# A change to a kernel

A Trainium2 kernel in raw Bass. Each change is traced through the code before it is run; then its result is given, and at the end why.

## The inputs

From the reference program:

~~~python
kernel_name = 'mk_dlrm_tower_d1_rec_r8_b3b4ac'
~~~

The reference program's inputs, by name, type and shape:

~~~text
dense_ctx: float32 [512, 16]
ids: int32 [512, 40]
tbl_0: float32 [1000, 32]
tbl_1: float32 [125000, 32]
tbl_2: float32 [1250, 32]
tbl_3: float32 [1000, 32]
tbl_4: float32 [12500, 32]
tbl_5: float32 [1000, 32]
tbl_6: float32 [125000, 32]
tbl_7: float32 [12500, 32]
tbl_8: float32 [1250, 32]
tbl_9: float32 [125000, 32]
tbl_10: float32 [1250, 32]
tbl_11: float32 [1250, 32]
tbl_12: float32 [1250, 32]
tbl_13: float32 [1000, 32]
tbl_14: float32 [1000, 32]
tbl_15: float32 [12500, 32]
tbl_16: float32 [1250, 32]
tbl_17: float32 [1250, 32]
tbl_18: float32 [1250, 32]
tbl_19: float32 [1250, 32]
tbl_20: float32 [1250, 32]
tbl_21: float32 [12500, 32]
tbl_22: float32 [1250, 32]
tbl_23: float32 [12500, 32]
tbl_24: float32 [1250, 32]
tbl_25: float32 [1000, 32]
tbl_26: float32 [1250, 32]
tbl_27: float32 [1000, 32]
tbl_28: float32 [12500, 32]
tbl_29: float32 [1250, 32]
tbl_30: float32 [125000, 32]
tbl_31: float32 [125000, 32]
tbl_32: float32 [12500, 32]
tbl_33: float32 [1250, 32]
tbl_34: float32 [1250, 32]
tbl_35: float32 [1000, 32]
tbl_36: float32 [1250, 32]
tbl_37: float32 [1000, 32]
tbl_38: float32 [12500, 32]
tbl_39: float32 [1250, 32]
W_top1: float32 [32, 512]
b_top1: float32 [512]
W_top2: float32 [512, 256]
b_top2: float32 [256]
W_top3: float32 [256, 1]
L0_rec_W: float32 [780, 32, 32]
L0_rec_dense_w: float32 [780, 16]
L0_rec_dense_b: float32 [16]
L0_rec_gamma: float32 [16]
L0_rec_beta: float32 [16]
~~~

## The kernel

This version passes the check below.

~~~python
import numpy as np
import concourse.bass as bass
from concourse import mybir
from contextlib import ExitStack
B, F, E, D = 512, 40, 32, 16
CTX = 16
N1, N2 = 512, 256
LN_EPS = 0.001
P = 128
BT = B // P
R = P // E
G = F // R
ROWS_OF = [sum(range(1, j + 1)) for j in range(G)]
NBR = G * (G + 1) // 2
HALVES = 2
BH = B // HALVES
TH = BH // P
CR = 4
NC = -(-NBR // CR)
RAW = 4
PRODS = 3
LAG = 2
RING = 6
XT = 4
HIGH_BITS = 0xFFFFF000
def build(nc, ids, tables, w_nat, w_dense, dense_b, gamma, beta, ctx_in, w1, b1, w2, b2, w3,
          ident_in, sel_in, out):
    fp32, f32r, i32, u32 = mybir.dt.float32, mybir.dt.float32r, mybir.dt.int32, mybir.dt.uint32
    ALU, ACT, AX = mybir.AluOpType, mybir.ActivationFunctionType, mybir.AxisListType
    with ExitStack() as ctx:
        def sb(name, shape, dt=fp32):
            return ctx.enter_context(nc.sbuf_tensor(name, shape, dt))
        def psum(name, shape, dt=fp32):
            return ctx.enter_context(nc.psum_tensor(name, shape, dt))
        def sem(name):
            return ctx.enter_context(nc.semaphore(name))
        w_stack = sb("w_stack", [P, R, NBR, P], f32r)
        x_stack = sb("x_stack", [P, G, R, BH], f32r)
        xT = sb("xT", [P, XT, BH])
        emb = sb("emb", [P, RING, TH, R, E])
        emb_high = sb("emb_high", [P, TH, R, E])
        emb_parts = sb("emb_parts", [P, TH, R, 2, E], f32r)
        wd_sb = sb("wd_sb", [P, NBR * R, D])
        prod = sb("prod", [P, PRODS, R, BH])
        ids_sb = sb("ids_sb", [P, F, BT], i32)
        ident_r = sb("ident_r", [P, P], f32r)
        spread = sb("spread", [P, 4 * R + 2, E], f32r)
        ident_raw = emb_high[:].rearrange("p t r e -> p (t r e)")[:, 0:P]
        ident = ident_r[:].bitcast(fp32)
        early = sb("early", [P, (RAW + 2) * CR * P])
        w_raw = early[:, 0:RAW * CR * P].rearrange("p (u c) -> p u c", u=RAW)
        w_high = early[:, RAW * CR * P:].rearrange("p (u c) -> p u c", u=2)
        w_parts = x_stack[:, G - 2:G].rearrange("p j q b -> p (j q b)").rearrange("p (s u c) -> p s u c", s=2, u=2)
        w_high_r, w_low_r = w_parts[:, 0], w_parts[:, 1]
        w2_sb = early[:, 0:N1 // P * N2].rearrange("p (k n) -> p k n", n=N2)
        a1_first = early[:, N1 // P * N2:N1 // P * (N2 + BH)].rearrange("p (k b) -> p k b", b=BH)
        a2 = early[:, N1 // P * (N2 + BH):N1 // P * (N2 + BH) + N2 // P * BH].rearrange("p (k b) -> p k b", b=BH)
        a1 = [a1_first, prod[:, 0]]
        y_sb = prod[0:1, 1, 0:HALVES, :]
        hT = early[:, 5 * CR * P:5 * CR * P + BH]
        catT = early[0:D + CTX, 5 * CR * P + BH:5 * CR * P + 2 * BH]
        w1_sb = sb("w1_sb", [D + CTX, N1])
        sel = sb("sel", [P, D])
        db_sb = sb("db_sb", [P, 1])
        gcol = sb("gcol", [D + CTX, 1])
        bcol = sb("bcol", [D + CTX, 1])
        b1_sb = sb("b1_sb", [P, N1 // P])
        b2_sb = sb("b2_sb", [P, N2 // P])
        w3_sb = sb("w3_sb", [P, N2 // P])
        h_sb = sb("h_sb", [P, TH, D])
        sq = sb("sq", [P, TH, D])
        var = sb("var", [P, TH])
        std = sb("std", [P, TH])
        rstd = sb("rstd", [P, TH])
        eps = sb("eps", [P, 1])
        cat = sb("cat", [P, BT, D + CTX])
        t_ps = [psum(f"t_ps{i}", [P, R, BH]) for i in range(2)]
        hT_ps = psum("hT_ps", [P, HALVES, BH])
        x_ps = [psum(f"x_ps{i}", [P, 2, BH]) for i in range(2)]
        top_ps = psum("top_ps", [P, BH])
        ids_in = sem("ids_in")
        gathered = [sem(f"gathered{g}") for g in range(HALVES * G)]
        w_in = [sem(f"w_in{i}") for i in range(RAW)]
        w_high_ready = sem("w_high_ready")
        w_split = sem("w_split")
        w_high_kept = sem("w_high_kept")
        w_spread = sem("w_spread")
        w_kept = {e: sem(f"w_kept_{e}") for e in ("act", "dve")}
        ident_kept = sem("ident_kept")
        ident_in_sb = sem("ident_in_sb")
        consts_in = sem("consts_in")
        top_in = sem("top_in")
        memset_done = sem("memset_done")
        high_ready = sem("high_ready")
        x_split = sem("x_split")
        high_kept = sem("high_kept")
        turned = sem("turned")
        xT_kept = sem("xT_kept")
        spread_x = sem("spread_x")
        x_kept = sem("x_kept")
        t_ready = sem("t_ready")
        prod_ready = sem("prod_ready")
        summed = sem("summed")
        h_copied = sem("h_copied")
        centred_ready = sem("centred_ready")
        ln = sem("ln")
        var_ready = sem("var_ready")
        std_ready = sem("std_ready")
        cat_ready = sem("cat_ready")
        cat_turned = sem("cat_turned")
        catT_ready = sem("catT_ready")
        l1_ready = sem("l1_ready")
        a1_ready = sem("a1_ready")
        l2_ready = sem("l2_ready")
        a2_ready = sem("a2_ready")
        y_ready = sem("y_ready")
        y_kept = sem("y_kept")
        stored = sem("stored")
        block = ctx.enter_context(nc.Block())
        NG = HALVES * G
        NS = HALVES * NBR
        ORDER = [(half, J, I) for half in range(HALVES) for J in range(G) for I in range(J + 1)]
        FIRST = [ORDER.index((g // G, g % G, 0)) for g in range(NG)]
        LAST = [ORDER.index((g // G, g % G, g % G)) for g in range(NG)]
        HALF_END = [LAST[G - 1], LAST[NG - 1]]
        AHEAD = 3
        TURN_AT, SPLIT_AT, SPREAD_AT = {}, {}, {}
        for g in range(AHEAD, NG):
            waits = g > G + 2
            TURN_AT[g] = FIRST[g] - (0 if waits else 2)
            SPLIT_AT[g] = max(LAST[g] - 5, FIRST[g]) if waits else LAST[g] - 5
            SPREAD_AT[g] = SPLIT_AT[g] + 1
        def groups_at(steps, s):
            return [g for g in range(AHEAD, NG) if s == steps[g]]
        def split_after_chunk(c):
            return [g for g in range(AHEAD) if c == 4 * (g + 1)]
        def spread_after_chunk(c):
            return [g for g in range(AHEAD) if c == min(4 * (g + 1) + 1, NC - 1)]
        KEPT = 4
        def chunk_rows(c):
            return min(CR, NBR - c * CR)
        def copier(c, q):
            return "act" if q < 2 or (q == 2 and c % 2 == 0) else "dve"
        def copied(engine, c, q):
            return sum(copier(*x) == engine for x in ((d, p) for d in range(c + 1) for p in range(R)) if x <= (c, q))
        def w_bank(q):
            return t_ps[q // 2][:, 2 * (q % 2):2 * (q % 2) + 2, :].rearrange("p a b -> p (a b)")
        def keep_spread(c, engine, copy):
            for q in range(R):
                if copier(c, q) == engine:
                    cols = chunk_rows(c) * P
                    copy(w_stack[:, q, c * CR:c * CR + chunk_rows(c), :].rearrange("p k c -> p (k c)"),
                         w_bank(q)[:, 0:cols], R * c + q + 1)
        CONSTS = 16 * R
        TOP = 16 * 10
        def blocks(I, J):
            return R if I < J else R - 1
        LN = 3
        PAUSE, EVERY = 20, 4
        L1, L2 = N1 // P, N2 // P
        NORMALISE = [("sums",), ("center",), ("variance",), ("scale",), ("turn",)]
        LAYER1 = [("layer1", c) for c in range(L1)]
        LAYER2 = [("layer2", c, k) for c in range(L2) for k in range(L1)]
        PIECES_AFTER = {HALF_END[0] + LAG + n: piece for n, piece in enumerate(NORMALISE)}
        PIECES_AFTER |= {HALF_END[0] + LAG + len(NORMALISE) + PAUSE + EVERY * c: piece for c, piece in enumerate(LAYER1)}
        def pieces_after(s):
            return [PIECES_AFTER[s]] if s in PIECES_AFTER else []
        END = ([(1, "sums")] + [(0, *p) for p in LAYER2[:1]] + [(1, "center")] + [(0, *p) for p in LAYER2[1:2]] +
               [(1, "variance")] + [(0, *p) for p in LAYER2[2:5]] + [(1, "scale"), (1, "turn")] +
               [(0, *p) for p in LAYER2[5:]] + [(1, *p) for p in LAYER1] + [(0, "layer3")] +
               [(1, *p) for p in LAYER2] + [(1, "layer3")])
        def layer1_bank(half, c):
            return top_ps[:] if half == 0 else t_ps[c // 2][:, 2 * (c % 2), :]
        def y_bank(half):
            return hT_ps[0:1, 0, :] if half == 0 else top_ps[0:1, :]
        @block.sync
        def _(sp):
            sp.dma_start(ids_sb[:], ids).then_inc(ids_in, 16)
            sp.dma_start(ident_raw, ident_in).then_inc(ident_in_sb, 16)
            for c in range(NC):
                if c >= RAW:
                    sp.wait_ge(w_split, c - RAW + 1)
                sp.dma_start(w_raw[:, c % RAW, 0:chunk_rows(c) * P],
                             w_nat[:, c * CR * P:(c * CR + chunk_rows(c)) * P]).then_inc(w_in[c % RAW], 16)
            for j in range(R):
                sp.dma_start(wd_sb[j * E:(j + 1) * E].rearrange("p k d -> p (k d)"),
                             w_dense[j:j + 1, :].to_broadcast([E, NBR * R * D])).then_inc(consts_in, 16)
            sp.wait_ge(memset_done, 1)
            sp.wait_ge(w_split, NC)
            for dst, src in ((sel[:], sel_in), (db_sb[0:D], dense_b), (gcol[0:D], gamma),
                             (bcol[0:D], beta), (w1_sb[:], w1), (b1_sb[:], b1),
                             (w2_sb, w2.rearrange("(k p) n -> p k n", p=P)), (b2_sb[:], b2),
                             (w3_sb[:], w3),
                             (cat[:, :, D:], ctx_in.rearrange("(t p) c -> p t c", p=P))):
                sp.dma_start(dst, src).then_inc(top_in, 16)
            sp.wait_ge(y_kept, HALVES)
            sp.dma_start(out, y_sb.rearrange("p h b -> p (h b)")).then_inc(stored, 16)
            sp.wait_ge(stored, 16)
        @block.gpsimd
        def _(pool):
            pool.wait_ge(ids_in, 16)
            for g in range(NG):
                half, J = divmod(g, G)
                if g >= RING:
                    pool.wait_ge(x_split, g - RING + 1)
                    pool.wait_ge(turned, g - RING + 1)
                for t in range(TH):
                    for r in range(R):
                        f = J * R + r
                        pool.indirect_dma_start(
                            emb[:, g % RING, t, r, :], None, tables[f],
                            bass.IndirectOffsetOnAxis(ap=ids_sb[:, f, half * TH + t:half * TH + t + 1], axis=0),
                        ).then_inc(gathered[g], 16)
        @block.scalar
        def _(act):
            def keep_high(g):
                act.wait_ge(high_ready, g + 1)
                if g >= 1:
                    act.wait_ge(spread_x, g)
                act.activation(emb_parts[:, :, :, 0, :], emb_high[:], ACT.Copy).then_inc(high_kept, 1)
            def keep_parts(g):
                act.wait_ge(spread_x, g + 1)
                for u in range(2):
                    for place in range(2):
                        act.activation(x_stack[place * 2 * E:(place + 1) * 2 * E, g % G, u::2, :],
                                       x_ps[0][u * 2 * E:(u + 1) * 2 * E], ACT.Copy).then_inc(x_kept, 1)
            def keep_xT(g):
                act.wait_ge(turned, g + 1)
                if g >= XT:
                    act.wait_ge(prod_ready, LAST[g - XT] + 1)
                act.activation(xT[:, g % XT, :], x_ps[1][:, 0, :], ACT.Copy).then_inc(xT_kept, 1)
            def top(half, piece, c=0, k=0):
                if piece == "variance":
                    act.wait_ge(var_ready, half + 1)
                    act.activation(std[:], var[:], ACT.Sqrt, bias=eps[:], scale=1.0 / D).then_inc(std_ready, 1)
                if piece == "turn":
                    act.wait_ge(cat_turned, half + 1)
                    if half == 0:
                        act.wait_ge(top_in, TOP)
                    act.activation(catT, top_ps[0:D + CTX, :], ACT.Identity, bias=bcol[:],
                                   scale=gcol[:]).then_inc(catT_ready, 1)
                if piece == "layer1":
                    act.wait_ge(l1_ready, L1 * half + c + 1)
                    act.activation(a1[half][:, c, :], layer1_bank(half, c), ACT.Relu, bias=b1_sb[:, c:c + 1]).then_inc(a1_ready, 1)
                if piece == "layer2" and k == L1 - 1:
                    act.wait_ge(l2_ready, L2 * half + c + 1)
                    act.activation(a2[:, c, :], x_ps[c][:, 0, :], ACT.Relu, bias=b2_sb[:, c:c + 1]).then_inc(a2_ready, 1)
                if piece == "layer3":
                    act.wait_ge(y_ready, half + 1)
                    act.activation(y_sb[:, half, :], y_bank(half), ACT.Copy).then_inc(y_kept, 1)
            act.wait_ge(memset_done, 1)
            act.activation(std[:, 0:1], eps[:], ACT.Sqrt)
            act.wait_ge(ident_in_sb, 16)
            act.activation(ident_r[:], ident_raw, ACT.Copy).then_inc(ident_kept, 1)
            for q in range(R):
                rows = slice(q * E, (q + 1) * E)
                act.activation(spread[rows, 4 * q + 2:4 * q + 4, :], ident_raw[rows, rows].unsqueeze(1).to_broadcast([E, 2, E]),
                               ACT.Copy).then_inc(ident_kept, 1)
            def keep_w_high(c):
                act.wait_ge(w_high_ready, c + 1)
                if c >= 2:
                    act.wait_ge(w_spread, R * (c - 1))
                cols = slice(0, chunk_rows(c) * P)
                act.activation(w_high_r[:, c % 2, cols], w_high[:, c % 2, cols], ACT.Copy).then_inc(w_high_kept, 1)
            def copy_w(dst, src, spread_count):
                act.wait_ge(w_spread, spread_count)
                act.activation(dst, src, ACT.Copy).then_inc(w_kept["act"], 1)
            keep_w_high(0)
            for c in range(NC):
                if c + 1 < NC:
                    keep_w_high(c + 1)
                keep_spread(c, "act", copy_w)
                for g in spread_after_chunk(c):
                    keep_xT(g)
                    keep_parts(g)
                for g in split_after_chunk(c):
                    keep_high(g)
            for s in range(NS):
                for g in groups_at(TURN_AT, s):
                    keep_xT(g)
                for g in groups_at(SPREAD_AT, s):
                    keep_parts(g)
                for g in groups_at(SPLIT_AT, s):
                    keep_high(g)
                for piece in pieces_after(s):
                    top(0, *piece)
            for half, *piece in END:
                top(half, *piece)
        @block.vector
        def _(dve):
            def split_chunk(c):
                cols = slice(0, chunk_rows(c) * P)
                dve.wait_ge(w_in[c % RAW], 16 * (c // RAW + 1))
                if c >= 2:
                    dve.wait_ge(w_high_kept, c - 1)
                    dve.wait_ge(w_split, c - 1)
                dve.tensor_scalar(w_high[:, c % 2, cols].bitcast(u32), w_raw[:, c % RAW, cols].bitcast(u32),
                                  HIGH_BITS, None, ALU.bitwise_and).then_inc(w_high_ready, 1)
                dve.wait_ge(w_high_ready, c + 1)
                if c >= 2:
                    dve.wait_ge(w_spread, R * (c - 1))
                dve.tensor_tensor(w_low_r[:, c % 2, cols], w_raw[:, c % RAW, cols], w_high[:, c % 2, cols],
                                  ALU.subtract).then_inc(w_split, 1)
            def copy_w(dst, src, spread_count):
                dve.wait_ge(w_spread, spread_count)
                dve.tensor_copy(dst, src).then_inc(w_kept["dve"], 1)
            def split_group(g):
                dve.wait_ge(gathered[g], 16 * R * TH)
                if g >= 1:
                    dve.wait_ge(high_kept, g)
                    dve.wait_ge(x_split, g)
                    dve.wait_ge(spread_x, g)
                x = emb[:, g % RING].rearrange("p t r e -> p (t r) e")
                high = emb_high[:].rearrange("p t r e -> p (t r) e")
                parts = emb_parts[:].rearrange("p t r s e -> p (t r) s e")
                dve.tensor_scalar(high.bitcast(u32), x.bitcast(u32), HIGH_BITS, None,
                                  ALU.bitwise_and).then_inc(high_ready, 1)
                dve.wait_ge(high_ready, g + 1)
                dve.tensor_tensor(parts[:, :, 1, :], x, high, ALU.subtract).then_inc(x_split, 1)
            def top(half, piece, c=0, k=0):
                if piece == "sums":
                    dve.wait_ge(summed, HALF_END[half] + 1)
                    if half == 0:
                        dve.wait_ge(top_in, TOP)
                    dve.tensor_scalar(hT, hT_ps[:, half, :], db_sb[:], None, ALU.add).then_inc(h_copied, 1)
                if piece == "variance":
                    centred = top_ps[:, 0:TH * D].rearrange("p (t d) -> p t d", d=D)
                    dve.wait_ge(centred_ready, half + 1)
                    dve.tensor_copy(h_sb[:], centred).then_inc(ln, 1)
                    dve.wait_ge(ln, LN * half + 1)
                    dve.tensor_tensor(sq[:], h_sb[:], h_sb[:], ALU.mult).then_inc(ln, 1)
                    dve.wait_ge(ln, LN * half + 2)
                    dve.tensor_reduce(var[:], sq[:], AX.X, ALU.add).then_inc(var_ready, 1)
                if piece == "scale":
                    dve.wait_ge(std_ready, half + 1)
                    dve.reciprocal(rstd[:], std[:]).then_inc(ln, 1)
                    dve.wait_ge(ln, LN * half + LN)
                    dve.tensor_tensor(cat[:, half * TH:(half + 1) * TH, 0:D], h_sb[:],
                                      rstd[:].unsqueeze(2).to_broadcast([P, TH, D]), ALU.mult).then_inc(cat_ready, 1)
            dve.memset(spread[:].bitcast(fp32), 0.0)
            dve.memset(hT_ps[:], 0.0)
            dve.memset(db_sb[:], 0.0)
            dve.memset(gcol[:], 1.0)
            dve.memset(bcol[:], 0.0)
            dve.memset(eps[:], LN_EPS).then_inc(memset_done, 1)
            split_chunk(0)
            for c in range(NC):
                if c + 1 < NC:
                    split_chunk(c + 1)
                keep_spread(c, "dve", copy_w)
                for g in split_after_chunk(c):
                    split_group(g)
            for s, (half, J, I) in enumerate(ORDER):
                g = half * G + J
                for ahead in groups_at(SPLIT_AT, s):
                    split_group(ahead)
                dve.wait_ge(t_ready, s + 1)
                if I == 0:
                    dve.wait_ge(xT_kept, g + 1)
                if s >= PRODS:
                    dve.wait_ge(summed, s - PRODS + 1)
                n = blocks(I, J)
                dve.tensor_tensor(prod[:, s % PRODS, 0:n, :], t_ps[s % 2][:, 0:n, :],
                                  xT[:, g % XT:g % XT + 1, :].to_broadcast([P, n, BH]), ALU.mult).then_inc(prod_ready, 1)
                for piece in pieces_after(s):
                    top(0, *piece)
            for half, *piece in END:
                top(half, *piece)
        @block.tensor
        def _(pe):
            def turn(g):
                pe.wait_ge(gathered[g], 16 * R * TH)
                if g >= 1:
                    pe.wait_ge(xT_kept, g)
                for t in range(TH):
                    last = pe.transpose(x_ps[1][:, 0, t * P:(t + 1) * P],
                                        emb[:, g % RING, t].rearrange("p r e -> p (r e)"), ident)
                last.then_inc(turned, 1)
            def spread_parts(g):
                pe.wait_ge(x_split, g + 1)
                pe.wait_ge(high_kept, g + 1)
                if g >= 1:
                    pe.wait_ge(x_kept, KEPT * g)
                for t in range(TH):
                    for r in range(0, R, 2):
                        last = pe.matmul(x_ps[0][:, r // 2, t * P:(t + 1) * P],
                                         emb_parts[:, t, r:r + 2].rearrange("p r s e -> p (r s e)"),
                                         ident_r[:], start=True, stop=True)
                last.then_inc(spread_x, 1)
            def sum_step(s):
                half, J, I = ORDER[s]
                row = ROWS_OF[J] + I
                pe.wait_ge(prod_ready, s + 1)
                if s == HALF_END[0] + 1:
                    pe.wait_ge(h_copied, 1)
                for q in range(blocks(I, J)):
                    last = pe.matmul(hT_ps[q * E:q * E + D, half, :], wd_sb[:, row * R + q, :], prod[:, s % PRODS, q, :],
                                     start=row == (0 if q < R - 1 else 1), stop=row == (NBR - 1 if q < R - 1 else NBR - 2))
                last.then_inc(summed, 1)
            def top(half, piece, c=0, k=0):
                if piece == "center":
                    pe.wait_ge(h_copied, half + 1)
                    for t in range(TH):
                        last = pe.matmul(top_ps[:, t * D:(t + 1) * D], hT[:, t * P:(t + 1) * P], sel[:], start=True,
                                         stop=True)
                    last.then_inc(centred_ready, 1)
                if piece == "turn":
                    pe.wait_ge(cat_ready, half + 1)
                    for t in range(TH):
                        last = pe.transpose(top_ps[0:D + CTX, t * P:(t + 1) * P], cat[:, half * TH + t, :], ident)
                    last.then_inc(cat_turned, 1)
                if piece == "layer1":
                    if c == 0:
                        pe.wait_ge(catT_ready, half + 1)
                    elif half == 0:
                        pe.wait_ge(a1_ready, c)
                    pe.matmul(layer1_bank(half, c), w1_sb[:, c * P:(c + 1) * P], catT, start=True,
                              stop=True).then_inc(l1_ready, 1)
                if piece == "layer2":
                    if c == 0:
                        pe.wait_ge(a1_ready, L1 * half + k + 1)
                    if k == 0 and half > 0:
                        pe.wait_ge(a2_ready, c + 1)
                    last = pe.matmul(x_ps[c][:, 0, :], w2_sb[:, k, c * P:(c + 1) * P], a1[half][:, k, :],
                                     start=k == 0, stop=k == L1 - 1)
                    if k == L1 - 1:
                        last.then_inc(l2_ready, 1)
                if piece == "layer3":
                    for k in range(L2):
                        pe.wait_ge(a2_ready, L2 * half + k + 1)
                        last = pe.matmul(y_bank(half), w3_sb[:, k:k + 1], a2[:, k, :], start=k == 0,
                                         stop=k == L2 - 1)
                    last.then_inc(y_ready, 1)
            pe.wait_ge(ident_kept, 1 + R)
            for c in range(NC):
                cols = slice(0, chunk_rows(c) * P)
                pe.wait_ge(w_high_kept, c + 1)
                pe.wait_ge(w_split, c + 1)
                for q in range(R):
                    if c >= 1:
                        e = copier(c - 1, q)
                        pe.wait_ge(w_kept[e], copied(e, c - 1, q))
                    pe.matmul(w_bank(q)[:, cols], spread[:, 4 * q + 2:4 * q + 6, :].rearrange("p s e -> p (s e)"),
                              w_high_r[:, c % 2, cols], start=True, stop=False)
                    pe.matmul(w_bank(q)[:, cols], spread[:, 4 * q:4 * q + 4, :].rearrange("p s e -> p (s e)"),
                              w_low_r[:, c % 2, cols], start=False, stop=True).then_inc(w_spread, 1)
                for g in spread_after_chunk(c):
                    turn(g)
                    spread_parts(g)
            for e in w_kept:
                pe.wait_ge(w_kept[e], copied(e, NC - 1, R - 1))
            for s, (half, J, I) in enumerate(ORDER):
                for g in groups_at(TURN_AT, s):
                    turn(g)
                for g in groups_at(SPREAD_AT, s):
                    spread_parts(g)
                row = ROWS_OF[J] + I
                if I == J:
                    pe.wait_ge(x_kept, KEPT * (half * G + J + 1))
                if s >= 2:
                    pe.wait_ge(prod_ready, s - 1)
                for q in range(blocks(I, J)):
                    last = pe.matmul(t_ps[s % 2][:, q, :], w_stack[:, q, row, :], x_stack[:, I, q, :],
                                     start=True, stop=True)
                last.then_inc(t_ready, 1)
                if s == LAG:
                    pe.wait_ge(consts_in, CONSTS)
                if s >= LAG:
                    sum_step(s - LAG)
                for piece in pieces_after(s):
                    top(0, *piece)
            for s in range(NS - LAG, NS):
                sum_step(s)
            for half, *piece in END:
                top(half, *piece)
def kernel(**inputs):
    import concourse.bacc as bacc
    from concourse.bass_utils import run_bass_kernel_spmd
    a = {k: np.ascontiguousarray(v) for k, v in inputs.items()}
    arrays = {}
    arrays["ids"] = np.ascontiguousarray(a["ids"].reshape(BT, P, F).transpose(1, 2, 0))
    for f in range(F):
        arrays[f"tbl_{f}"] = a[f"tbl_{f}"]
    pair = np.full((F, F), -1)
    pair[np.triu_indices(F, 1)] = np.arange(F * (F - 1) // 2)
    w_nat = np.zeros((R, E, NBR, R, E), a["L0_rec_W"].dtype)
    w_dense = np.zeros((R, NBR, R, D), a["L0_rec_dense_w"].dtype)
    for J in range(G):
        for I in range(J + 1):
            for q in range(R):
                for r in range(R):
                    p = pair[I * R + q, J * R + r]
                    if p >= 0:
                        w_nat[q, :, ROWS_OF[J] + I, r, :] = a["L0_rec_W"][p]
                        w_dense[r, ROWS_OF[J] + I, q, :] = a["L0_rec_dense_w"][p]
    arrays["w_nat"] = w_nat.reshape(P, NBR * P)
    arrays["w_dense"] = w_dense.reshape(R, NBR * R * D)
    arrays["dense_b"] = a["L0_rec_dense_b"].reshape(D, 1)
    arrays["gamma"] = a["L0_rec_gamma"].reshape(D, 1)
    arrays["beta"] = a["L0_rec_beta"].reshape(D, 1)
    arrays["ctx_in"] = a["dense_ctx"]
    arrays["w1"] = a["W_top1"]
    arrays["b1"] = np.ascontiguousarray(a["b_top1"].reshape(N1 // P, P).T)
    arrays["w2"] = a["W_top2"]
    arrays["b2"] = np.ascontiguousarray(a["b_top2"].reshape(N2 // P, P).T)
    arrays["w3"] = np.ascontiguousarray(a["W_top3"].reshape(N2 // P, P).T)
    arrays["ident_in"] = np.eye(P, dtype=np.float32)
    arrays["sel_in"] = np.concatenate([np.eye(E, D, dtype=np.float32) -
                                       np.where(np.arange(E)[:, None] < D, np.float32(1 / D), np.float32(0))] * R, axis=0)
    nc = bacc.Bacc("TRN2", target_bir_lowering=False, num_devices=1)
    ap = {n: nc.dram_tensor(n, v.shape, mybir.dt.from_np(v.dtype), kind="ExternalInput").ap() for n, v in arrays.items()}
    out = nc.dram_tensor("out", (B, 1), mybir.dt.float32, kind="ExternalOutput").ap()
    tables = [ap.pop(f"tbl_{f}") for f in range(F)]
    build(nc, tables=tables, out=out.rearrange("b o -> o b"), **ap)
    r = run_bass_kernel_spmd(nc, [arrays], core_ids=[0])
    return r.results[0]["out"]
~~~

## The check

Each version is built for the chip and then run in the instruction-level simulator with its race detector on. The run must end, and the outputs must be finite and agree with the reference within bounds. A version can fail by a data race, a semaphore race, a deadlock, NaN or inf, wrong values, a read of memory that it has not written, or a refusal by the build. The simulator fills memory that was never written with NaN and refuses most reads of bytes that still belong to an earlier tile. The race detector takes semaphore waits and drains, with what follows from them, as order. Queue order serves between TensorE's matmuls and transposes, except in the row-tile case below; on another engine it does not order a compute instruction's write after an earlier compute instruction's read, whatever the distance. It also counts as data races, when nothing orders them, two engines on one PSUM bank and 32-partition quadrant, reads included; two matmuls from different row tiles of one tiling mode into one bank and quadrant; and two Pool instructions in which different Q7 cores both read or both write the same 16 partitions, the cores being counted from each operand's start partition. A wait on an engine's compute instruction covers its earlier compute instructions. Most reads of SBUF or PSUM bytes last written under another tensor's name are refused, padding included.

## Change 1, to the kernel above

~~~diff
--- before.py
+++ after.py
@@ -156,21 +156,23 @@
         def blocks(I, J):
             return R if I < J else R - 1
         LN = 3
-        PAUSE, EVERY = 20, 4
         L1, L2 = N1 // P, N2 // P
+        PAUSE, EVERY, MID = 24, 3, L1
         NORMALISE = [("sums",), ("center",), ("variance",), ("scale",), ("turn",)]
         LAYER1 = [("layer1", c) for c in range(L1)]
         LAYER2 = [("layer2", c, k) for c in range(L2) for k in range(L1)]
+        BETWEEN, AFTER = LAYER1 + LAYER2[:MID], LAYER2[MID:]
         PIECES_AFTER = {HALF_END[0] + LAG + n: piece for n, piece in enumerate(NORMALISE)}
-        PIECES_AFTER |= {HALF_END[0] + LAG + len(NORMALISE) + PAUSE + EVERY * c: piece for c, piece in enumerate(LAYER1)}
+        PIECES_AFTER |= {HALF_END[0] + LAG + len(NORMALISE) + PAUSE + EVERY * c: piece for c, piece in enumerate(BETWEEN)}
         def pieces_after(s):
             return [PIECES_AFTER[s]] if s in PIECES_AFTER else []
-        END = ([(1, "sums")] + [(0, *p) for p in LAYER2[:1]] + [(1, "center")] + [(0, *p) for p in LAYER2[1:2]] +
-               [(1, "variance")] + [(0, *p) for p in LAYER2[2:5]] + [(1, "scale"), (1, "turn")] +
-               [(0, *p) for p in LAYER2[5:]] + [(1, *p) for p in LAYER1] + [(0, "layer3")] +
-               [(1, *p) for p in LAYER2] + [(1, "layer3")])
+        END = ([(1, "sums")] + [(0, *p) for p in AFTER[:1]] + [(1, "center")] + [(0, *p) for p in AFTER[1:2]] +
+               [(1, "variance")] + [(0, *p) for p in AFTER[2:]] + [(1, "scale"), (1, "turn")] +
+               [(0, "layer3")] + [(1, *p) for p in LAYER1 + LAYER2] + [(1, "layer3")])
         def layer1_bank(half, c):
             return top_ps[:] if half == 0 else t_ps[c // 2][:, 2 * (c % 2), :]
+        def layer2_bank(half, c):
+            return top_ps[:] if half == 0 and c == 0 else x_ps[c][:, 0, :]
         def y_bank(half):
             return hT_ps[0:1, 0, :] if half == 0 else top_ps[0:1, :]
         @block.sync
@@ -244,7 +246,7 @@
                     act.activation(a1[half][:, c, :], layer1_bank(half, c), ACT.Relu, bias=b1_sb[:, c:c + 1]).then_inc(a1_ready, 1)
                 if piece == "layer2" and k == L1 - 1:
                     act.wait_ge(l2_ready, L2 * half + c + 1)
-                    act.activation(a2[:, c, :], x_ps[c][:, 0, :], ACT.Relu, bias=b2_sb[:, c:c + 1]).then_inc(a2_ready, 1)
+                    act.activation(a2[:, c, :], layer2_bank(half, c), ACT.Relu, bias=b2_sb[:, c:c + 1]).then_inc(a2_ready, 1)
                 if piece == "layer3":
                     act.wait_ge(y_ready, half + 1)
                     act.activation(y_sb[:, half, :], y_bank(half), ACT.Copy).then_inc(y_kept, 1)
@@ -418,10 +420,10 @@
                               stop=True).then_inc(l1_ready, 1)
                 if piece == "layer2":
                     if c == 0:
-                        pe.wait_ge(a1_ready, L1 * half + k + 1)
+                        pe.wait_ge(a1_ready, L1 * half + (k if half else L1 - 1) + 1)
                     if k == 0 and half > 0:
                         pe.wait_ge(a2_ready, c + 1)
-                    last = pe.matmul(x_ps[c][:, 0, :], w2_sb[:, k, c * P:(c + 1) * P], a1[half][:, k, :],
+                    last = pe.matmul(layer2_bank(half, c), w2_sb[:, k, c * P:(c + 1) * P], a1[half][:, k, :],
                                      start=k == 0, stop=k == L1 - 1)
                     if k == L1 - 1:
                         last.then_inc(l2_ready, 1)
~~~

### Trace

1. The hunks in order.
- Constants: `PAUSE, EVERY` go from 20, 4 to 24, 3; `MID = L1` is new. `BETWEEN` is LAYER1 plus the first MID entries of LAYER2, and `AFTER` is the rest. `PIECES_AFTER` now schedules `BETWEEN`. This affects the order on PE, ACT and DVE.
- `END` is rebuilt with `AFTER`; (0, "layer3") now precedes the half-1 LAYER1.
- `layer2_bank` is new: top_ps for half 0, c 0, otherwise x_ps[c].
- ACT layer2 reads `layer2_bank` and writes a2[:, c], incrementing a2_ready.
- PE layer2 with c == 0 waits a1_ready at 4 in half 0 and writes `layer2_bank`.

2. Schedule numbers. G = 10, NBR = 55, NS = 110, HALF_END = [54, 109]. NORMALISE sits after steps 56 to 60. The new base is 54 + 2 + 5 + 24 = 85, with stride 3 and 8 pieces. Layer1 c = 0..3 falls at 85, 88, 91, 94; layer2 c = 0, k = 0..3 falls at 97, 100, 103, 106. The last is 106 < 110, so no piece is dropped. `AFTER` is (c1, k0..3): slices `[:1]`, `[1:2]`, `[2:]` give 1 + 1 + 2 = 4, all issued. Every matmul is issued exactly once.

3. Does the c = 0 accumulation in top_ps overwrite layer1 output still being read? At s = 97 PE runs `pe.wait_ge(a1_ready, L1 * half + (k if half else L1 - 1) + 1)`, which is 4. ACT's fourth layer1 activation, the last layer1 reader of top_ps, increments a1_ready to 4. The write is ordered after it. Between 97 and 106 nothing else on PE targets top_ps (turn and spread use x_ps, steps use t_ps, sums use hT_ps), so the start flag at k = 0 and the accumulation at k = 1..3 stand undisturbed. Closed.

4. Are the operands in place at s = 97..106? w2_sb lies in early columns 0..1023, a1_first in 1024..2047, a2 in 2048..2559, hT in 2560..2815 and catT in 2816..3071. w2 and b2 arrive under top_in, waited at TOP by DVE in sums of half 0 and by ACT in turn of half 0; PE follows through h_copied. a2 now gets written at s = 106 where w_high once lay. ACT waits l2_ready 1, and PE had waited w_high_kept and w_split to their end, so the old w_high readers are ordered. All the tensors are views of `early`, so the name is the same. Closed.

5. Deadlock? PE at 97 waits for ACT's piece at 94. ACT at 94 first does keep_high(18): g = 18 has FIRST 91, LAST 99, SPLIT 94, SPREAD 95. That waits for DVE's split at the head of step 94, which needs spread_x 18 and the gather, none of them after PE 97. ACT at 106 waits l2_ready 1, which PE raises at 106. ACT owes nothing to PE or DVE between 106 and the end that they need inside the loop: xT_kept 20 comes at TURN_AT[19] = 100, high_kept at 104, x_kept 80 at SPREAD_AT[19] = 105. No cycle.

6. Is x_ps[1] free for half 0, c = 1 in END? PE has no wait of its own there: c is not 0 and half is 0. Its last reader is keep_xT(19). DVE waits `xT_kept, g + 1` = 20 at s = 100, and PE's last sum_step waits prod_ready 110, so the read is ordered. a1[0] was covered by a1_ready 4. For half 1, c = 0 on x_ps[0], the last reader is keep_parts(19); PE waits x_kept 4 × 20 = 80 at s = 109. Closed.

7. Who still reads top_ps when END begins? On ACT at s = 106: `act.activation(a2[:, c, :], layer2_bank(half, c), ...)` with half 0, c 0 reads top_ps and increments a2_ready to 1. On PE, after sum_step(108) and sum_step(109), END issues (0, layer2, c1, k0) into x_ps[1] and then (1, "center"):
`pe.matmul(top_ps[:, t * D:(t + 1) * D], hT[...], sel[:], start=True, stop=True)`.
This writes top_ps columns 0..31 over all partitions. Does any wait put it after the ACT read?
- Its own wait is `pe.wait_ge(h_copied, half + 1)` = 2, raised by DVE sums of half 1.
- That DVE instruction waits only summed ≥ 110 in half 1, raised by PE.
- summed 110 rests on prod_ready 110 from DVE. DVE's ACT-side waits are xT_kept up to 20, high_kept and std_ready, all raised by ACT at step 104 or earlier.
- PE's own latest ACT wait is x_kept 80 at s = 109, raised by keep_parts(19), which ACT issues at s = 105, before the activation at 106.

8. Could a later ACT increment carry it? After s = 106 ACT has nothing in steps 107 to 109. In END its first instruction with a wait is either the a2 write for c = 1 or the variance activation, which waits var_ready 2; that needs centred_ready 2 and so follows the center matmul. The waits on a2_ready are PE's `if k == 0 and half > 0` and layer3, both issued after (1, "center"). The k0 matmul of c = 1 in half 0 takes neither branch. So no path leads from the ACT read of top_ps to the PE write.

9. Did the old order hold here by chance? The old last half-0 ACT read of top_ps was layer1 c = 3 at s = 93. ACT then ran keep_xT(19) at 100 and keep_parts(19) at 105, whose increments DVE and PE waited for, and a wait on an engine's compute instruction covers its earlier compute instructions. The new read at 106 lies just past the last of these, so that cover is lost.

10. Does distance in time save it? Steps 107 to 109 and two sums separate the two, so the values probably come out right. The detector counts order by semaphores, however, and the Trainium skill's page on PSUM says TensorE writing and ScalarE reading one bank and quadrant must be kept apart by a semaphore guard, since the hardware does not arbitrate. Columns 0..31 also overlap the 256 columns being read, so it is a write after read on the same bytes as well.

11. Remaining places. (0, layer3) writes hT_ps[0:1, 0, :] after center's h_copied 2, so DVE's read of that bank is finished. It waits a2_ready 1 and 2 before reading a2. Half-1 ACT writes of a2 wait l2_ready 3, after layer3 of half 0 on PE. Half-1 layer1 banks in t_ps were released by prod_ready 110. (1, layer3) on top_ps follows catT_ready 2. These hold.

12. Forecast: the sequence ends and the arithmetic is sound, but the half-1 center matmul on top_ps has no order against ACT's half-0 a2 read of the same bank. A data race should be reported, ahead of any difference in values.

Verdict before the run: it fails with a data race (chance of passing: 4 in 100).

### Result

The version failed with a data race.

~~~text
PsumBankConflict: PSUM bank conflict (core 0): PE WRITE(top_ps) and the earlier Activation READ(top_ps) both use PSUM bank 7, partitions 0-31, and nothing orders them: the earlier instruction is Activation instruction #182 and engine PE is only synchronized with Activation instructions through #181.
Prior Instruction I-957 : ACT Activation wait:S[l2_ready]>=1 out=[dt.float32@early_set+2048:[[3072, 128], [1, 256]]] in=[dt.float32@top_ps_set:[[256, 128], [1, 256]], dt.float32@b2_sb_set:[[2, 128], [1, 1]], 1, 0] func=ActivationFunctionType.Relu  update:S[a2_ready]++1
Current Instruction I-3150 :  PE Matmult wait:S[h_copied]>=2 out=[dt.float32@top_ps_set:[[256, 128], [1, 16]]] in=[dt.float32@sel_set:[[16, 128], [1, 16]], dt.float32@early_set+2560:[[3072, 128], [1, 128]]] start_tensor_calc=True stop_tensor_calc=True tile_size=(128, 128) tile_position=(0, 0) 
~~~

## Trying a fix

Step 7 already found this fault. Activation #182, the `a2` activation with `l2_ready` >= 1, reads `top_ps` in bank 7; PE's center matmul waits only `h_copied` >= 2, which covers Activation through #181. PE needs a wait on `a2_ready` 1 before that matmul.

~~~diff
--- before.py
+++ after.py
@@ -403,4 +403,6 @@
                 if piece == "center":
                     pe.wait_ge(h_copied, half + 1)
+                    if half > 0:
+                        pe.wait_ge(a2_ready, 1)
                     for t in range(TH):
                         last = pe.matmul(top_ps[:, t * D:(t + 1) * D], hT[:, t * P:(t + 1) * P], sel[:], start=True,
~~~

Only ACT's first `a2` activation raises `a2_ready` to 1, so the wait puts the center matmul after its read of `top_ps`. That activation needs `l2_ready` 1, which PE raises after step 106, before `END`, so no cycle arises. The next increment comes from the same engine, in order. Later writes to `top_ps` on PE inherit the order. The remaining risk is a second fault behind the first; steps 6 and 11 hold, so it looks small. Chance of passing: 94 in 100.

The patched version passed the check.

The patched version passed the check, which confirms that a wait on `a2_ready` 1 before half 1's center matmul closes the reported conflict and that the check finds no second fault behind it; it was not run on a chip. The patch cures the fault and keeps the whole of the change. It holds that matmul, and what PE issues after it, until ACT's read of `top_ps` is done.

## Why change 1 failed

The rule is that two engines using one PSUM bank and quadrant, a read included, need a semaphore order between them. It comes from the check and from the Trainium skill's page on PSUM, which says that the hardware does not arbitrate and that an overlap can corrupt data. Before the change, the waits on `keep_xT(19)` and `keep_parts(19)` gave that order. Whether the two accesses would overlap in time on a chip was not run; several steps lie between them.

The trace in hindsight. The forecast was right, by the real cause. Steps 7 and 8 decided it, and step 9 named what had protected the old order. Step 1 is false in one point: the order on DVE does not change, since DVE's `top` has no branch for `layer1`, `layer2` or `layer3`, and its `sums`, `variance` and `scale` pieces keep their order. Step 7's list of DVE's waits on ACT leaves out `w_high_kept`, which is raised before step 0. Step 8 leaves open which ACT wait comes first in `END`; it is the variance activation's, since `(1, "variance")` precedes `AFTER[2:]`, which holds the last piece of c = 1. The forecast rests on none of these. Step 10's remark that the values "probably come out right" is a guess, which the run that stopped at the conflict does not settle. The pass of the patched version is consistent with the places closed in steps 3 to 6 and 11, in the simulator only.

To carry over. When a change to a software pipeline makes the last read of a shared PSUM bank come later, by moving a piece or, as here, by giving the bank to another piece, check that the next use of that bank and quadrant by another engine still waits for the read itself or for a compute instruction or a drain that the reading engine issued after it; here the cover came from waits on unrelated later work and was lost by one instruction.
